# Filler matmuls on the tensor engine at start-up, in the opening and in the closing, and an earlier square root for the last batch item

A Trainium2 kernel in raw Bass, reviewed for correctness before it was run.

## The reference

~~~python
import numpy as np
import jax
import jax.numpy as jnp
def _softmax(x, axis=-1):
    return jax.nn.softmax(x, axis=axis)
def _gelu(x):
    return jax.nn.gelu(x, approximate=True)
def _silu(x):
    return jax.nn.silu(x)
def _sigmoid(x):
    return jax.nn.sigmoid(x)
def _layernorm(x, axis=-1, eps=1e-05):
    m = jnp.mean(x, axis=axis, keepdims=True)
    v = jnp.var(x, axis=axis, keepdims=True)
    return (x - m) / jnp.sqrt(v + eps)
def _scatter_add(tgt, idx, src, axis=0):
    return tgt.at[idx].add(src)
def _segment_sum(src, seg, n):
    return jax.ops.segment_sum(src, seg, n)
kernel_name = 'mk_xattn_seq_d2_seqx_r4_a3666f'
def setup_inputs(seed: int=0):
    np.random.seed(seed)
    _w = jnp.asarray
    def _rec_inputs():
        import jax
        import jax.numpy as jnp
        _rk = jax.random.key(seed)
        x = -0.0002928 + 1 * jax.random.normal(jax.random.fold_in(_rk, 1), (32, 128, 512), jnp.float32)
        _lenS = 128 - jax.random.randint(jax.random.fold_in(_rk, 7), (32,), 0, max(1, 128 // 4) + 1, jnp.int32)
        _lenS2 = 128 - jax.random.randint(jax.random.fold_in(_rk, 8), (32,), 0, max(1, 128 // 4) + 1, jnp.int32)
        _ctx_2048P = jax.random.normal(jax.random.fold_in(_rk, 11), (32, 16, 512), jnp.float32)
        _ctx_2048c = jax.random.dirichlet(jax.random.fold_in(_rk, 511), 0.3 * jnp.ones((16,), jnp.float32), (32, 128))
        _ctx_2048t = jnp.einsum('bsk,bkd->bsd', _ctx_2048c, _ctx_2048P)
        _ctx_2048t = _ctx_2048t * jax.lax.rsqrt(jnp.mean(jnp.square(_ctx_2048t)) + 1e-12) * 0.953939
        ctx_2048 = -1.39393e-06 + 0.999914 * (_ctx_2048t + 0.3 * jax.random.normal(jax.random.fold_in(_rk, 611), (32, 128, 512), jnp.float32))
        return (x, ctx_2048)
    x, ctx_2048 = _rec_inputs()
    def _L0_xattn_setup():
        import jax, jax.numpy as jnp
        import numpy as np
        EPS = 1e-05
        def _inorm(x):
            m = jnp.mean(x, axis=-1, keepdims=True)
            v = jnp.var(x, axis=-1, keepdims=True)
            return (x - m) * jax.lax.rsqrt(v + EPS)
        def _conv1x1(W, b, x):
            return jnp.einsum('oc,bct->bot', W, x) + b[None, :, None]
        key = jax.random.key(seed)
        ks = jax.random.split(key, 10)
        B, C, T = (4, 128, 512)
        s = 1.0 / np.sqrt(C)
        return {'x_c': jax.random.normal(ks[0], (B, C, T), jnp.float32), 'x_s': jax.random.normal(ks[1], (B, C, T), jnp.float32), 'Wn': jax.random.normal(ks[2], (C, C), jnp.float32) * s, 'bn': jax.random.normal(ks[3], (C,), jnp.float32) * s, 'Wm': jax.random.normal(ks[4], (C, C), jnp.float32) * s, 'bm': jax.random.normal(ks[5], (C,), jnp.float32) * s, 'Wl': jax.random.normal(ks[6], (C, C), jnp.float32) * s, 'bl': jax.random.normal(ks[7], (C,), jnp.float32) * s, 'Wo': jax.random.normal(ks[8], (C, C), jnp.float32) * s, 'bo': jax.random.normal(ks[9], (C,), jnp.float32) * s}
    _L0_xattn_all = _L0_xattn_setup()
    _L0_xattn_in = {k: v for k, v in _L0_xattn_all.items() if k in ('Wn', 'bn', 'Wm', 'bm', 'Wl', 'bl', 'Wo', 'bo')}
    del _L0_xattn_all
    def _L1_xattn_setup():
        import jax, jax.numpy as jnp
        import numpy as np
        E, H, L, B = (512, 32, 256, 4)
        S = E // H
        DM, DD = (32, 64)
        def _ln(x, w, b, eps=1e-05):
            m = x.mean(-1, keepdims=True)
            v = ((x - m) ** 2).mean(-1, keepdims=True)
            return (x - m) / jnp.sqrt(v + eps) * w + b
        def _block(x, state, ln1_w, ln1_b, ln2_w, ln2_b, maa_x, maa_w1, maa_w2, maa_stack, time_decay, td_w1, td_w2, u, Wr, Wk, Wv, Wg, Wo, gn_w, gn_b, ffn_maa_k, ffn_maa_r, Wfk, Wfr, Wfv):
            b, l, e = x.shape
            h = u.shape[0]
            s_ = e // h
            xa = _ln(x, ln1_w, ln1_b)
            sx = jnp.concatenate([state[:, 1:2] - xa[:, :1], xa[:, :-1] - xa[:, 1:]], axis=1)
            xxx = jnp.tanh((xa + sx * maa_x) @ maa_w1).reshape(b, l, 5, DM)
            xxx = jnp.einsum('blfd,fde->blfe', xxx, maa_w2)
            xm = xa[:, :, None] + sx[:, :, None] * (maa_stack + xxx)
            xk, xw, xv, xr, xg = (xm[:, :, j] for j in range(5))
            w = jnp.exp(-jnp.exp(time_decay + jnp.tanh(xw @ td_w1) @ td_w2)).reshape(b, l, h, s_)
            r = (xr @ Wr.T).reshape(b, l, h, s_)
            k = (xk @ Wk.T).reshape(b, l, h, s_)
            v = (xv @ Wv.T).reshape(b, l, h, s_)
            g = jax.nn.silu(xg @ Wg.T)
            s0 = state[:, 2:2 + s_].reshape(b, h, s_, s_)
            def step(s, rkvw):
                r_t, k_t, v_t, w_t = rkvw
                a = k_t[..., :, None] * v_t[..., None, :]
                out = jnp.einsum('bhi,bhij->bhj', r_t, u * a + s)
                s = a + w_t[..., :, None] * s
                return (s, out)
            rkvw = tuple((jnp.moveaxis(t, 1, 0) for t in (r, k, v, w)))
            _, out = jax.lax.scan(step, s0, rkvw)
            out = jnp.moveaxis(out, 0, 1).reshape(b, l, e)
            og = out.reshape(b, l, h, s_)
            m = og.mean(-1, keepdims=True)
            va = ((og - m) ** 2).mean(-1, keepdims=True)
            og = ((og - m) / jnp.sqrt(va + 1e-05)).reshape(b, l, e) * gn_w + gn_b
            x1 = x + og * g @ Wo.T
            xc = _ln(x1, ln2_w, ln2_b)
            sx2 = jnp.concatenate([state[:, 0:1] - xc[:, :1], xc[:, :-1] - xc[:, 1:]], axis=1)
            xk2 = xc + sx2 * ffn_maa_k
            xr2 = xc + sx2 * ffn_maa_r
            rr = jax.nn.sigmoid(xr2 @ Wfr.T)
            kk = jnp.square(jax.nn.relu(xk2 @ Wfk.T))
            return x1 + rr * (kk @ Wfv.T)
        key = jax.random.key(seed)
        ks = jax.random.split(key, 24)
        sc = 0.02
        d = {'x': jax.random.normal(ks[0], (B, L, E), jnp.float32), 'state': jax.random.normal(ks[1], (B, 2 + S, E), jnp.float32) * 0.1, 'ln1_w': jnp.ones((E,), jnp.float32), 'ln1_b': jnp.zeros((E,), jnp.float32), 'ln2_w': jnp.ones((E,), jnp.float32), 'ln2_b': jnp.zeros((E,), jnp.float32), 'maa_x': jax.random.normal(ks[2], (E,), jnp.float32) * 0.1, 'maa_w1': jax.random.normal(ks[3], (E, 5 * DM), jnp.float32) * sc, 'maa_w2': jax.random.normal(ks[4], (5, DM, E), jnp.float32) * sc, 'maa_stack': jax.random.normal(ks[5], (1, 5, E), jnp.float32) * 0.1, 'time_decay': jax.random.normal(ks[6], (E,), jnp.float32) * 0.5, 'td_w1': jax.random.normal(ks[7], (E, DD), jnp.float32) * sc, 'td_w2': jax.random.normal(ks[8], (DD, E), jnp.float32) * sc, 'u': jax.random.normal(ks[9], (H, S, 1), jnp.float32) * 0.1, 'Wr': jax.random.normal(ks[10], (E, E), jnp.float32) * sc, 'Wk': jax.random.normal(ks[11], (E, E), jnp.float32) * sc, 'Wv': jax.random.normal(ks[12], (E, E), jnp.float32) * sc, 'Wg': jax.random.normal(ks[13], (E, E), jnp.float32) * sc, 'Wo': jax.random.normal(ks[14], (E, E), jnp.float32) * sc, 'gn_w': jnp.ones((E,), jnp.float32), 'gn_b': jnp.zeros((E,), jnp.float32), 'ffn_maa_k': jax.random.normal(ks[15], (E,), jnp.float32) * 0.1, 'ffn_maa_r': jax.random.normal(ks[16], (E,), jnp.float32) * 0.1, 'Wfk': jax.random.normal(ks[17], (E, E), jnp.float32) * sc, 'Wfr': jax.random.normal(ks[18], (E, E), jnp.float32) * sc, 'Wfv': jax.random.normal(ks[19], (E, E), jnp.float32) * sc}
        return d
    _L1_xattn_all = _L1_xattn_setup()
    _L1_xattn_in = {k: v for k, v in _L1_xattn_all.items() if k in ('ln1_w', 'ln1_b', 'ln2_w', 'ln2_b', 'maa_x', 'maa_w1', 'maa_w2', 'maa_stack', 'time_decay', 'td_w1', 'td_w2', 'u', 'Wr', 'Wk', 'Wv', 'Wg', 'Wo', 'gn_w', 'gn_b', 'ffn_maa_k', 'ffn_maa_r', 'Wfk', 'Wfr', 'Wfv')}
    del _L1_xattn_all
    return {'x': x, 'ctx_2048': ctx_2048, 'L0_xattn_Wn': _L0_xattn_in['Wn'], 'L0_xattn_bn': _L0_xattn_in['bn'], 'L0_xattn_Wm': _L0_xattn_in['Wm'], 'L0_xattn_bm': _L0_xattn_in['bm'], 'L0_xattn_Wl': _L0_xattn_in['Wl'], 'L0_xattn_bl': _L0_xattn_in['bl'], 'L0_xattn_Wo': _L0_xattn_in['Wo'], 'L0_xattn_bo': _L0_xattn_in['bo'], 'L1_xattn_ln1_w': _L1_xattn_in['ln1_w'], 'L1_xattn_ln1_b': _L1_xattn_in['ln1_b'], 'L1_xattn_ln2_w': _L1_xattn_in['ln2_w'], 'L1_xattn_ln2_b': _L1_xattn_in['ln2_b'], 'L1_xattn_maa_x': _L1_xattn_in['maa_x'], 'L1_xattn_maa_w1': _L1_xattn_in['maa_w1'], 'L1_xattn_maa_w2': _L1_xattn_in['maa_w2'], 'L1_xattn_maa_stack': _L1_xattn_in['maa_stack'], 'L1_xattn_time_decay': _L1_xattn_in['time_decay'], 'L1_xattn_td_w1': _L1_xattn_in['td_w1'], 'L1_xattn_td_w2': _L1_xattn_in['td_w2'], 'L1_xattn_u': _L1_xattn_in['u'], 'L1_xattn_Wr': _L1_xattn_in['Wr'], 'L1_xattn_Wk': _L1_xattn_in['Wk'], 'L1_xattn_Wv': _L1_xattn_in['Wv'], 'L1_xattn_Wg': _L1_xattn_in['Wg'], 'L1_xattn_Wo': _L1_xattn_in['Wo'], 'L1_xattn_gn_w': _L1_xattn_in['gn_w'], 'L1_xattn_gn_b': _L1_xattn_in['gn_b'], 'L1_xattn_ffn_maa_k': _L1_xattn_in['ffn_maa_k'], 'L1_xattn_ffn_maa_r': _L1_xattn_in['ffn_maa_r'], 'L1_xattn_Wfk': _L1_xattn_in['Wfk'], 'L1_xattn_Wfr': _L1_xattn_in['Wfr'], 'L1_xattn_Wfv': _L1_xattn_in['Wfv']}
def reference(x, ctx_2048, L0_xattn_Wn, L0_xattn_bn, L0_xattn_Wm, L0_xattn_bm, L0_xattn_Wl, L0_xattn_bl, L0_xattn_Wo, L0_xattn_bo, L1_xattn_ln1_w, L1_xattn_ln1_b, L1_xattn_ln2_w, L1_xattn_ln2_b, L1_xattn_maa_x, L1_xattn_maa_w1, L1_xattn_maa_w2, L1_xattn_maa_stack, L1_xattn_time_decay, L1_xattn_td_w1, L1_xattn_td_w2, L1_xattn_u, L1_xattn_Wr, L1_xattn_Wk, L1_xattn_Wv, L1_xattn_Wg, L1_xattn_Wo, L1_xattn_gn_w, L1_xattn_gn_b, L1_xattn_ffn_maa_k, L1_xattn_ffn_maa_r, L1_xattn_Wfk, L1_xattn_Wfr, L1_xattn_Wfv):
    import jax
    import jax.numpy as jnp
    def _L0_xattn_ref(x_c, x_s, Wn, bn, Wm, bm, Wl, bl, Wo, bo):
        import jax, jax.numpy as jnp
        import numpy as np
        EPS = 1e-05
        def _inorm(x):
            m = jnp.mean(x, axis=-1, keepdims=True)
            v = jnp.var(x, axis=-1, keepdims=True)
            return (x - m) * jax.lax.rsqrt(v + EPS)
        def _conv1x1(W, b, x):
            return jnp.einsum('oc,bct->bot', W, x) + b[None, :, None]
        Mn = _conv1x1(Wn, bn, _inorm(x_c))
        Mm = _conv1x1(Wm, bm, _inorm(x_s))
        A = jax.nn.softmax(jnp.einsum('bct,bcs->bts', Mn, Mm), axis=-1)
        Ml = _conv1x1(Wl, bl, x_s)
        Mo = jnp.einsum('bcs,bts->bct', Ml, A)
        return _conv1x1(Wo, bo, Mo) + x_c
    def _L1_xattn_ref(x, state, ln1_w, ln1_b, ln2_w, ln2_b, maa_x, maa_w1, maa_w2, maa_stack, time_decay, td_w1, td_w2, u, Wr, Wk, Wv, Wg, Wo, gn_w, gn_b, ffn_maa_k, ffn_maa_r, Wfk, Wfr, Wfv):
        import jax, jax.numpy as jnp
        import numpy as np
        E, H, L, B = (512, 32, 256, 4)
        S = E // H
        DM, DD = (32, 64)
        def _ln(x, w, b, eps=1e-05):
            m = x.mean(-1, keepdims=True)
            v = ((x - m) ** 2).mean(-1, keepdims=True)
            return (x - m) / jnp.sqrt(v + eps) * w + b
        def _block(x, state, ln1_w, ln1_b, ln2_w, ln2_b, maa_x, maa_w1, maa_w2, maa_stack, time_decay, td_w1, td_w2, u, Wr, Wk, Wv, Wg, Wo, gn_w, gn_b, ffn_maa_k, ffn_maa_r, Wfk, Wfr, Wfv):
            b, l, e = x.shape
            h = u.shape[0]
            s_ = e // h
            xa = _ln(x, ln1_w, ln1_b)
            sx = jnp.concatenate([state[:, 1:2] - xa[:, :1], xa[:, :-1] - xa[:, 1:]], axis=1)
            xxx = jnp.tanh((xa + sx * maa_x) @ maa_w1).reshape(b, l, 5, DM)
            xxx = jnp.einsum('blfd,fde->blfe', xxx, maa_w2)
            xm = xa[:, :, None] + sx[:, :, None] * (maa_stack + xxx)
            xk, xw, xv, xr, xg = (xm[:, :, j] for j in range(5))
            w = jnp.exp(-jnp.exp(time_decay + jnp.tanh(xw @ td_w1) @ td_w2)).reshape(b, l, h, s_)
            r = (xr @ Wr.T).reshape(b, l, h, s_)
            k = (xk @ Wk.T).reshape(b, l, h, s_)
            v = (xv @ Wv.T).reshape(b, l, h, s_)
            g = jax.nn.silu(xg @ Wg.T)
            s0 = state[:, 2:2 + s_].reshape(b, h, s_, s_)
            def step(s, rkvw):
                r_t, k_t, v_t, w_t = rkvw
                a = k_t[..., :, None] * v_t[..., None, :]
                out = jnp.einsum('bhi,bhij->bhj', r_t, u * a + s)
                s = a + w_t[..., :, None] * s
                return (s, out)
            rkvw = tuple((jnp.moveaxis(t, 1, 0) for t in (r, k, v, w)))
            _, out = jax.lax.scan(step, s0, rkvw)
            out = jnp.moveaxis(out, 0, 1).reshape(b, l, e)
            og = out.reshape(b, l, h, s_)
            m = og.mean(-1, keepdims=True)
            va = ((og - m) ** 2).mean(-1, keepdims=True)
            og = ((og - m) / jnp.sqrt(va + 1e-05)).reshape(b, l, e) * gn_w + gn_b
            x1 = x + og * g @ Wo.T
            xc = _ln(x1, ln2_w, ln2_b)
            sx2 = jnp.concatenate([state[:, 0:1] - xc[:, :1], xc[:, :-1] - xc[:, 1:]], axis=1)
            xk2 = xc + sx2 * ffn_maa_k
            xr2 = xc + sx2 * ffn_maa_r
            rr = jax.nn.sigmoid(xr2 @ Wfr.T)
            kk = jnp.square(jax.nn.relu(xk2 @ Wfk.T))
            return x1 + rr * (kk @ Wfv.T)
        return _block(x, state, ln1_w, ln1_b, ln2_w, ln2_b, maa_x, maa_w1, maa_w2, maa_stack, time_decay, td_w1, td_w2, u, Wr, Wk, Wv, Wg, Wo, gn_w, gn_b, ffn_maa_k, ffn_maa_r, Wfk, Wfr, Wfv)
    x = _L0_xattn_ref(x, ctx_2048, L0_xattn_Wn, L0_xattn_bn, L0_xattn_Wm, L0_xattn_bm, L0_xattn_Wl, L0_xattn_bl, L0_xattn_Wo, L0_xattn_bo)
    x = _L1_xattn_ref(x, ctx_2048, L1_xattn_ln1_w, L1_xattn_ln1_b, L1_xattn_ln2_w, L1_xattn_ln2_b, L1_xattn_maa_x, L1_xattn_maa_w1, L1_xattn_maa_w2, L1_xattn_maa_stack, L1_xattn_time_decay, L1_xattn_td_w1, L1_xattn_td_w2, L1_xattn_u, L1_xattn_Wr, L1_xattn_Wk, L1_xattn_Wv, L1_xattn_Wg, L1_xattn_Wo, L1_xattn_gn_w, L1_xattn_gn_b, L1_xattn_ffn_maa_k, L1_xattn_ffn_maa_r, L1_xattn_Wfk, L1_xattn_Wfr, L1_xattn_Wfv)
    return x
_drawn_inputs = setup_inputs
def setup_inputs(seed=0):
    import zlib
    import numpy as np
    out = dict(_drawn_inputs(seed))
    spreads = {'L1_xattn_ln1_w': (1.0, 0.2),
     'L1_xattn_ln1_b': (0.0, 0.448),
     'L1_xattn_ln2_w': (1.0, 0.6),
     'L1_xattn_ln2_b': (0.0, 0.8),
     'L1_xattn_gn_w': (1.0, 0.6),
     'L1_xattn_gn_b': (0.0, 0.8)}
    factors = {'L0_xattn_bm': 8.0,
     'L1_xattn_maa_x': 8.0,
     'L1_xattn_maa_w1': 4.756,
     'L1_xattn_maa_w2': 4.708,
     'L1_xattn_td_w1': 8.0,
     'L1_xattn_td_w2': 8.0,
     'L1_xattn_u': 5.056,
     'L1_xattn_ffn_maa_k': 8.0,
     'L1_xattn_ffn_maa_r': 8.0,
     'L1_xattn_Wfr': 6.67}
    for name, (base, spread) in spreads.items():
        noise = np.random.default_rng([zlib.crc32(name.encode()), seed]).standard_normal(out[name].shape)
        drawn = base * np.exp(spread * noise) if base else spread * noise
        out[name] = jnp.asarray(drawn.astype(out[name].dtype))
    for name, factor in factors.items():
        out[name] = (out[name] * factor).astype(out[name].dtype)
    return out
~~~

## The kernel before

This version passed the check below.

Parts that the change does not touch are left out, as marked.

~~~python
from contextlib import ExitStack
import concourse.bass as bass
from concourse import mybir
F32 = mybir.dt.float32
ALU = mybir.AluOpType
ACT = mybir.ActivationFunctionType
X = mybir.AxisListType.X
NB = 32
P = 128
E = 512
C = E // P
HS = 16
H = E // HS
HC = H // C
UJ = 16
U = C
WJ = 8
V = 2 * U
T2 = P // 2
CONSTS = 14
LAGS = 5
FIRST, LAST = 5, NB - 1
DM = 32
DD = 64
EPS = 1e-5
MIX = "kwvrg"
ORDER = "vwkrg"
COLS = {"ln1_w": 0, "ln1_b": 4, "ln2_w": 8, "ln2_b": 12, "maa_x": 16, "time_decay": 20,
        "ffn_maa_k": 24, "ffn_maa_r": 28, "u": 32, "maa_stack": 36, "bn": 56, "bm": 57, "bl": 58, "bo": 59,
        "gn_w": 60, "gn_b": 64}
NPAR = 68
BIG = ["Wv", "Wk", "Wr", "Wg", "Wo", "Wfk", "Wfr", "Wfv"]
# ... lines 33 to 50 left out
FRONT_JOBS = [(j, int(lag)) for j, lag in (x.split(":") for x in (
    "O:1 Rp:2 V:0 G:2 Tx:1 Mn:0 Mm:0 W1:1 S0:0 Wt:1 S1:0 S2:0 Mv:1 Mw:1 S3:0 Mk:1 Mr:1 Mg:1 Vp:1 "
    "D1:1 Kp:1 T0:0 T1:0 T2:0 D2:1 E2:1 T3:0").split())]
BACK_JOBS = [(j, int(lag)) for j, lag in (x.split(":") for x in (
    "Tx2:4 FK:4 C:3 C2:3 FR:4 FV:4 Tg:3 Wo:3").split())]
FRONT_BANKS, BACK_BANKS, SUM_BANK, O_BANK = [0, 1, 2, 3], [6, 7], 4, 5
def build(nc, x_c, x_s, state, params, att_w, big_w, maa_w1, maa_w2, td_w1, td_w2, out, v_dram):
    with ExitStack() as ctx:
        def sb(name, shape):
            return ctx.enter_context(nc.sbuf_tensor(name, shape, F32))
        def sem(name):
            return ctx.enter_context(nc.semaphore(name))
        bank = [ctx.enter_context(nc.psum_tensor(f"bank{i}", [P, E], F32)) for i in range(8)]
# ... lines 64 to 75 left out
        W = {name: sb(name, [P, C, E]) for name in BIG}
# ... lines 77 to 117 left out
        A = sb("A", [P, 2, UJ, P])
        S = sb("S", [P, UJ, T2])
# ... lines 120 to 221 left out
        def bank_free(job, n):
            jobs, banks, q = ring_of(job)
            s = n + jobs[q][1]
            while True:
# ... lines 226 to 233 left out
                before = s - lag
                if s >= 0 and not 0 <= before < NB:
                    continue
                return steps.sem, steps.count(label, before)
        block = ctx.enter_context(nc.Block())
        @block.sync
        def _(sp):
# ... lines 241 to 262 left out
            def load_st0(n, p):
                v0 = held(sp, regs[0], pool_tail.count("xc20", n - 2))
                sp.wait_ge(pool_tail.sem, v0)
                sp.dma_start(st0[:, p, :], of(state, n)[:, ST0:ST0 + C]).then_inc(st0_loaded[p], 16)
            def load_vrep(n, p, v):
# ... lines 268 to 377 left out
        def _(eng):
            po = nc.gpsimd
            regs = [eng.alloc_register(f"pool_wait{i}") for i in range(3)]
            po.memset(ident[:, :], 0.0).then_inc(pool_const, 1)
            po.memset(head_rep[:, :], 1.0).then_inc(pool_const, 1)
            po.memset(slide[:, :], 0.0).then_inc(pool_const, 1)
            po.memset(mhalf[:, :], -0.5).then_inc(pool_const, 1)
            po.memset(wrep[:, :, :, 0], 0.0).then_inc(pool_const, 1)
            eng.wait_ge(pool_const, 5)
            po.affine_select(out=ident[:, :], in_=ident[:, :], compare_op=ALU.not_equal, fill=1.0, base=0,
                             pattern=[[-1, P]], channel_multiplier=1).then_inc(pool_const, 1)
            rep = head_rep[:, :].rearrange("p (h j) -> p h j", j=HS)
            po.affine_select(out=rep, in_=rep, compare_op=ALU.is_ge, fill=0.0, base=0,
                             pattern=[[-HS, HC], [0, HS]], channel_multiplier=1).then_inc(pool_const, 1)
            eng.wait_ge(pool_const, 7)
            po.affine_select(out=rep, in_=rep, compare_op=ALU.is_ge, fill=0.0, base=HS - 1,
                             pattern=[[HS, HC], [0, HS]], channel_multiplier=-1).then_inc(pool_const, 1)
            eng.wait_ge(pool_const, 8)
            po.tensor_copy(slide[:, 3 * HC:4 * HC], rep[:, :, 0]).then_inc(pool_const, 1)
            def mix_factors():
                eng.wait_ge(setup_loaded[0], 32)
                gn = par[:, COLS["gn_w"]:COLS["gn_w"] + 2 * C].rearrange("p (k c) -> p k c", k=2)
                po.tensor_scalar(gnh[:, :, :], gn, 0.5, None, ALU.mult).then_inc(pool_const, 1)
                ln = par[:, COLS["ln2_w"]:COLS["ln2_w"] + 2 * C].rearrange("p (k c) -> p k c", k=2)
                for i, name in enumerate(("ffn_maa_k", "ffn_maa_r")):
                    mix = par[:, COLS[name]:COLS[name] + C].unsqueeze(1).broadcast_to([P, 2, C])
                    po.tensor_tensor(prev[:, i, :, :], ln, mix, ALU.mult).then_inc(pool_const, 1)
                eng.wait_ge(pool_const, 12)
                for i in range(2):
                    po.tensor_tensor(here[:, i, :, :], ln, prev[:, i, :, :], ALU.subtract).then_inc(pool_const, 1)
            def rstd_of(rs, var, var_sem, var_count, own, label, n):
                v0 = held(eng, regs[0], var_count)
# ... lines 410 to 417 left out
            def tail_hrs(n, m, p):
                if n < NB - 1:
                    rstd_of(hrs[:, :], hvar[:, :], dve_tail.sem, dve_tail.count("var", n), pool_tail, "hve", n)
                else:
                    eng.wait_ge(dve_tail.sem, dve_tail.count("var", n))
                    po.tensor_scalar(hrs[:, :], hvar[:, :], EPS, None, ALU.add).then_inc(pool_tail.sem, 2)
            def tail_rstd(n, m, p):
                rstd_of(rstd2[:, :], mv2[:, 1:2], dve_tail.sem, dve_tail.count("ag", n), pool_tail, "ve", n)
            def mid_xa0(n, m, p):
                v0 = held(eng, regs[0], 16 * (m + 1))
# ... lines 428 to 456 left out
            def tail_xc20(n, m, p):
# ... lines 458 to 462 left out
                po.tensor_tensor(xp2[:, :, :, 0], st0[:, p, :].unsqueeze(1).broadcast_to([P, 2, C]), mix,
                                 ALU.mult).then_inc(pool_tail.sem, 1)
            def fin_out(n, m, p):
                if n < NB - 1:
                    eng.wait_ge(dve_fin.sem, dve_fin.count("y", n))
                    po.tensor_tensor(rr[:, :], rr[:, :], x1[:, :], ALU.add).then_inc(pool_fin.sem, 1)
# ... lines 469 to 610 left out
        def _(eng):
            ve_ = nc.vector
            regs = [eng.alloc_register("vector_wait")]
            def fold_wo():
                eng.wait_ge(setup_loaded[0], 32)
                eng.wait_ge(pe_setup, 2)
                ve_.tensor_copy(wolT[:, :], bank[0][:, 0:P]).then_inc(dve_setup, 1)
                ve_.tensor_tensor(bo2[:, :], bank[1][:, 0:1], col("bo", 0), ALU.add).then_inc(dve_setup, 1)
                eng.wait_ge(dve_setup, 2)
            def minus_mean(nm, mean, rs, pool, pool_label, own, n):
# ... lines 621 to 633 left out
            def att_max(n, m, p, t):
                eng.wait_ge(pe_att.sem, pe_att.count(f"S{t}", n))
                ve_.tensor_reduce(nmax[:, t:t + 1], bank_of(f"S{t}")[:, :], X, ALU.max,
                                  negate=True).then_inc(dve_att.sem, 1)
            def att_rinv(n, m, p, t):
                eng.wait_ge(act_att.sem, act_att.count(f"p{t}", n))
# ... lines 640 to 758 left out
            def tail_gn(n, m, p):
                eng.wait_ge(pe_tail.sem, pe_tail.count("To", n))
                if n == NB - 1:
                    eng.wait_ge(last_sd, 1)
                    ve_.reciprocal(hrs[:, :], hrs[:, :]).then_inc(last_rs, 1)
                    eng.wait_ge(last_rs, 1)
                else:
                    eng.wait_ge(pool_tail.sem, pool_tail.count("hrs", n))
                ve_.tensor_tensor(heads(oc[:, :]), heads(bank[O_BANK][:, :]), over_head(hrs[:, :]),
                                  ALU.mult).then_inc(dve_tail.sem, 1)
            def tail_gate(n, m, p):
                if n == NB - 1:
                    eng.wait_ge(dve_mid.sem, dve_mid.count("g", n))
                eng.wait_ge(act_tail.sem, act_tail.count("oT", n))
# ... lines 773 to 784 left out
            def tail_rstd(n, m, p):
                minus_mean(nmr2[:, :], mv2[:, 0:1], rstd2[:, :], pool_tail, "rs", dve_tail, n)
            def tail_mix(n, m, p, i):
                eng.wait_ge(pool_tail.sem, pool_tail.count("xc20", n))
                dst, label = ((xk2, "xk"), (xr2, "xr"))[i]
                if n == NB - 1:
                    eng.wait_ge(last_tx, 1)
                    for c in range(C):
                        last = ve_.tensor_scalar(xp2[:, i, c, 1:P + 1], bank[SUM_BANK][:, c * P:(c + 1) * P],
                                                 prev[:, i, 0, c:c + 1], prev[:, i, 1, c:c + 1], ALU.mult, ALU.add)
                    last.then_inc(last_xp, 1)
# ... lines 796 to 798 left out
            def fin_y(n, m, p):
                eng.wait_ge(act_fin.sem, act_fin.count("rr", n))
                if n < NB - 1:
                    eng.wait_ge(pe_fin.sem, pe_fin.count("FV", n))
                    ve_.tensor_tensor(rr[:, :], bank_of("FV")[:, :], rr[:, :], ALU.mult).then_inc(dve_fin.sem, 1)
                else:
                    for half in range(2):
# ... lines 806 to 808 left out
                        else:
                            eng.wait_ge(pe_fin.sem, pe_fin.count("FV", n))
                        ve_.tensor_tensor(rr[:, y], (bank_of("FV"), bank[O_BANK])[half][:, y], rr[:, y], ALU.mult).then_inc(last_y, 1)
                        eng.wait_ge(last_y, half + 1)
                        ve_.tensor_tensor(rr[:, y], rr[:, y], x1[:, y], ALU.add).then_inc(last_out, 1)
# ... lines 814 to 1243 left out
        def _(eng):
            sc = nc.scalar
            eng.wait_ge(pool_const, 4)
            sc.activation(early[:, :], mhalf[:, 0:1], ACT.Exp)
            eng.wait_ge(setup_loaded[0], 32)
            eng.wait_ge(pool_const, 9)
            def head_scale():
                for c in range(C):
# ... lines 1252 to 1298 left out
            def mid_bias(n, m, p, f):
                eng.wait_ge(pe_mid.sem, pe_mid.count(f"M{f}", n))
                for c in range(C):
                    ps = bank_of(f"M{f}")[:, c * P:(c + 1) * P]
                    last = sc.activation(ps, ps, ACT.Identity, bias=col("maa_stack", c, MIX.index(f)))
                last.then_inc(act_mix.sem, 1)
            def mid_v(n, m, p):
# ... lines 1306 to 1323 left out
            def mid_ez(n, m, p):
                eng.wait_ge(pe_mid.sem, pe_mid.count("D2", n))
                eng.wait_ge(pool_ez2.sem, pool_ez2.count("e2", n - 1))
                eng.wait_ge(dve_pre.sem, dve_pre.count("kw", n - 1))
                eng.wait_ge(dve_pre.sem, dve_pre.count("rw", n - 1))
                for c in range(C):
                    ps = bank_of("D2" if c < 2 else "E2")
                    last = sc.activation(ez[:, c, :], ps[:, c % 2 * P:(c % 2 + 1) * P], ACT.Exp,
                                         bias=col("time_decay", c))
                last.then_inc(act_mid.sem, 1)
            def mid_w(n, m, p):
                eng.wait_ge(act_mid.sem, act_mid.count("ez", n))
                sc.activation(ez[:, :, :], ez[:, :, :], ACT.Exp, scale=-1.0).then_inc(act_mid.sem, 1)
            def decay(n, m, p, c):
                eng.wait_ge(pool_ez2.sem, pool_ez2.count("e2", n))
                eng.wait_ge(dve_scan.sem, dve_scan.count(f"s{c}", n - 1))
                sc.activation(wrep[:, c, :, 1:T2], ez2[:, c, 0:T2 - 1].unsqueeze(1).broadcast_to([P, WJ, T2 - 1]),
                              ACT.Copy).then_inc(act_decay.sem, 1)
            def mid_r(n, m, p):
                eng.wait_ge(pe_mid.sem, pe_mid.count("Rp", n))
                eng.wait_ge(pool_wkv.sem, pool_wkv.count("rk", n - 1))
                eng.wait_ge(pool_rk2.sem, pool_rk2.count("rk2", n - 1))
                eng.wait_ge(dve_pre.sem, dve_pre.count("rw", n - 1))
                sc.activation(rT[:, :, :], by_chunk(bank_of("Rp")[:, :]), ACT.Copy)
                eng.wait_ge(dve_read.sem, dve_read.count(f"q{U - 1}", n - 2))
                sc.activation(first(rt[:, p, :, :]), first(by_chunk(bank_of("Rp")[:, :])), ACT.Copy).then_inc(act_mid.sem, 1)
            def mid_th(n, m, p):
                eng.wait_ge(pe_mid.sem, pe_mid.count("G", n))
                eng.wait_ge(dve_tail.sem, dve_tail.count("og", n - 2))
                sc.activation(gT[:, p, :, :], by_chunk(bank_of("G")[:, :]), ACT.Tanh, scale=0.5).then_inc(act_mid.sem, 1)
            def tail_o4(n, m, p):
                eng.wait_ge(pe_wkv.sem, pe_wkv.count(f"r{U - 1}", n))
                eng.wait_ge(pe_tail.sem, pe_tail.count("Tx2", n - 1))
                sc.activation(o4, by_chunk(bank[SUM_BANK][:, :]), ACT.Copy).then_inc(act_tail.sem, 1)
            def tail_sq(n, m, p):
                eng.wait_ge(pe_tail.sem, pe_tail.count("To", n))
                sc.activation(sq[:, :], bank[O_BANK][:, :], ACT.Square, scale=0.25).then_inc(act_tail.sem, 1)
                if n == NB - 1:
                    sc.activation(nmax[:, 0:1], ident[:, 0:1], ACT.Sqrt)
            def last_root():
                eng.wait_ge(pool_tail.sem, pool_tail.count("hrs", NB - 1))
                sc.activation(hrs[:, :], hrs[:, :], ACT.Sqrt).then_inc(last_sd, 1)
            def tail_oT(n, m, p):
                if n == NB - 1:
                    last_root()
                if n == 0:
                    eng.wait_ge(pool_const, CONSTS)
                eng.wait_ge(pe_tail.sem, pe_tail.count("Tg", n))
                for c in range(C):
                    last = sc.activation(ogT[:, c, :], bank_of("Tg")[:, c * P:(c + 1) * P], ACT.Identity,
                                         bias=gnh[:, 1, c:c + 1], scale=gnh[:, 0, c:c + 1])
                last.then_inc(act_tail.sem, 1)
            def tail_xhat(n, m, p):
                eng.wait_ge(dve_tail.sem, dve_tail.count("nm", n))
                sc.activation(xhat2[:, :], x1[:, :], ACT.Identity, bias=nmr2[:, :],
                              scale=rstd2[:, :]).then_inc(act_tail.sem, 1)
            def tail_xc2(n, m, p, i):
                eng.wait_ge(pe_tail.sem, pe_tail.count("Tx2", n))
                eng.wait_ge(dve_tail.sem, dve_tail.count("xr2", n - 1))
                eng.wait_ge(pe_fin.sem, pe_fin.count(("FV", "FR")[i], n - 1))
                dst, label = ((xk2, "xk"), (xr2, "xr"))[i]
                for c in range(C):
                    ps = bank_of("Tx2")[:, c * P:(c + 1) * P]
                    last = sc.activation(dst[:, c, :], ps, ACT.Identity,
                                         bias=here[:, i, 1, c:c + 1], scale=here[:, i, 0, c:c + 1])
                    if n < NB - 1:
                        last = sc.activation(xp2[:, i, c, 1:P + 1], ps, ACT.Identity,
                                             bias=prev[:, i, 1, c:c + 1], scale=prev[:, i, 0, c:c + 1])
                last.then_inc(act_tail.sem, 1)
            def fin_kr(n, m, p):
                eng.wait_ge(pe_fin.sem, pe_fin.count("FV", n - 1))
                if n < NB - 1:
                    eng.wait_ge(pe_tail.sem, pe_tail.count("FK", n))
                    sc.activation(kk[:, :, :], by_chunk(bank_of("FK")[:, :]), ACT.Relu).then_inc(act_fin.sem, 1)
            def fin_kk(n, m, p):
                if n < NB - 1:
                    eng.wait_ge(act_fin.sem, act_fin.count("kr", n))
                    sc.activation(kk[:, :, :], kk[:, :, :], ACT.Square).then_inc(act_fin.sem, 1)
                else:
                    for c in range(C - 1):
                        eng.wait_ge(last_fk, c + 1)
                        sc.activation(ogT[:, c, :], bank[c][:, 0:P], ACT.Relu).then_inc(last_kr, 1)
                        eng.wait_ge(last_kr, c + 1)
                        sc.activation(ogT[:, c, :], ogT[:, c, :], ACT.Square).then_inc(last_kk, 1)
                    eng.wait_ge(pe_tail.sem, pe_tail.count("FK", n))
                    sc.activation(ogT[:, C - 1, :], bank[C - 1][:, 0:P], ACT.Relu).then_inc(act_fin.sem, 1)
                    eng.wait_ge(act_fin.sem, act_fin.count("kr", n))
                    sc.activation(ogT[:, C - 1, :], ogT[:, C - 1, :], ACT.Square).then_inc(act_fin.sem, 1)
# ... lines 1412 to 1418 left out
            def fin_store(n, m, p):
                if n < NB - 1:
                    eng.wait_ge(pool_fin.sem, pool_fin.count("out", n))
                    eng.dma_start(out[n], rr[:, :]).then_inc(out_stored, 16)
# ... lines 1423 to 1739 left out
                decay(*at(31), 3)
                fin_kr(*at(29))
                tail_o4(*at(30))
                tail_sq(*at(30))
                fin_kk(*at(29))
                fin_rr(*at(29))
                fin_rs(*at(29))
                tail_oT(*at(30))
                tail_xhat(*at(30))
                tail_xc2(*at(30), 0)
                fin_store(*at(29))
                tail_xc2(*at(30), 1)
                mid_th(*at(31))
                fin_kr(*at(30))
                fin_kk(*at(30))
                tail_o4(*at(31))
                tail_sq(*at(31))
                fin_rr(*at(30))
                fin_rs(*at(30))
                tail_oT(*at(31))
                fin_store(*at(30))
                tail_xhat(*at(31))
                tail_xc2(*at(31), 0)
                tail_xc2(*at(31), 1)
                fin_kr(*at(31))
                fin_kk(*at(31))
                fin_rr(*at(31))
                fin_rs(*at(31))
                fin_store(*at(31))
            opening()
            run(step)
            closing()
            eng.wait_ge(out_stored, 16 * (NB + 1))
        @block.tensor
        def _(eng):
            pe = nc.tensor
            eng.wait_ge(setup_loaded[0], 32)
            pe.matmul(bank[0][:, 0:P], attw[:, 2, :], attw[:, 3, :], start=True, stop=True).then_inc(pe_setup, 1)
            pe.matmul(bank[1][:, 0:1], attw[:, 3, :], col("bl", 0), start=True, stop=True).then_inc(pe_setup, 1)
            eng.wait_ge(dve_setup, 2)
            eng.wait_ge(pool_const, 9)
            def proj_T(job, w, src):
                ps = bank_of(job)
                for o in range(C):
                    for c in range(C):
                        last = pe.matmul(ps[:, o * P:(o + 1) * P], w[:, c, o * P:(o + 1) * P], src[:, c, :],
                                         start=(c == 0), stop=(c == C - 1))
                return last
            def proj_N(job, w, src):
                for c in range(C):
                    last = pe.matmul(bank_of(job)[:, :], src[:, c, :], w[:, c, :], start=(c == 0), stop=(c == C - 1))
                return last
            def transposes(job, src):
                for c in range(C):
                    last = pe.transpose(bank_of(job)[:, c * P:(c + 1) * P], src(c), ident[:, :])
                return last
            def att_M(n, m, p, i):
                job, src, label = (("Mn", xn, "xn"), ("Mm", yn, "yn"))[i]
                eng.wait_ge(act_att.sem, act_att.count(label, n))
                eng.wait_ge(*bank_free(job, n))
                pe.matmul(bank_of(job)[:, :], attw[:, i, :], src, start=True, stop=True).then_inc(pe_att.sem, 1)
            def att_V(n, m, p):
                eng.wait_ge(x_loaded[p], 32 * (m + 1))
                eng.wait_ge(*bank_free("V", n))
                for c in range(C):
                    last = pe.matmul(bank_of("V")[:, c * P:(c + 1) * P], xs[:, p, c * P:(c + 1) * P], wolT[:, :],
                                     start=True, stop=True)
                last.then_inc(pe_att.sem, 1)
            def att_S(n, m, p, t):
                eng.wait_ge(act_att.sem, act_att.count("Mm", n))
                eng.wait_ge(*bank_free(f"S{t}", n))
                pe.matmul(bank_of(f"S{t}")[:, :], Mn[:, t * P:(t + 1) * P], Mm,
                          start=True, stop=True).then_inc(pe_att.sem, 1)
            def att_T(n, m, p, c):
                eng.wait_ge(act_att.sem, act_att.count("n3", n))
                eng.wait_ge(*bank_free(f"T{c}", n))
                transposes(f"T{c}", lambda t: prob[:, t, c * P:(c + 1) * P]).then_inc(pe_att.sem, 1)
            def att_O(n, m, p):
                eng.wait_ge(act_att.sem, act_att.count("v", n))
                eng.wait_ge(*bank_free("O", n))
                for c in range(C):
                    eng.wait_ge(act_att.sem, act_att.count(f"T{c}", n))
                    last = pe.matmul(bank_of("O")[:, :], v_att[:, c, :], probT[:, c, :],
                                     start=(c == 0), stop=(c == C - 1))
                last.then_inc(pe_att.sem, 1)
# ... lines 1825 to 1828 left out
            def mid_W1(n, m, p):
# ... lines 1830 to 1833 left out
                for c in range(C):
                    last = pe.matmul(bank_of("W1")[:, 0:5 * DM], xx[:, c, :], w1[:, c, :],
                                     start=(c == 0), stop=(c == C - 1))
                last.then_inc(pe_mid.sem, 1)
            def mid_Wt(n, m, p):
                eng.wait_ge(act_mid.sem, act_mid.count("tn", n))
                eng.wait_ge(*bank_free("Wt", n))
                pe.transpose(bank_of("Wt")[:, 0:P], txn[:, 0:P], ident[:, :])
                pe.transpose(bank_of("Wt")[0:3 * DM, P:2 * P], txn[:, 2 * DM:5 * DM], ident[:, :]).then_inc(pe_mid.sem, 1)
            def mid_M(n, m, p, fs):
                eng.wait_ge(act_mid.sem, act_mid.count("tx", n))
                for f in fs:
                    eng.wait_ge(*bank_free(f"M{f}", n))
                for c in range(C):
                    for f in fs:
                        i = MIX.index(f)
                        w, x_ = (w2g[2 * DM:3 * DM, :], txg[2 * DM:3 * DM, :]) if f == "g" else \
                            (w2[DM * i:DM * i + DM, :], tx[DM * i:DM * i + DM, :])
                        last = pe.matmul(bank_of(f"M{f}")[:, c * P:(c + 1) * P], w[:, c * P:(c + 1) * P], x_,
                                         start=True, stop=True)
                        if c == C - 1:
                            last.then_inc(pe_mid.sem, 1)
# ... lines 1856 to 1865 left out
            def mid_D1(n, m, p):
                eng.wait_ge(pool_mid.sem, pool_mid.count("fw", n))
                eng.wait_ge(*bank_free("D1", n))
                for c in range(C):
                    last = pe.matmul(bank_of("D1")[:, 0:P], tw1[:, c, :], xf_of("w")[:, c, :],
                                     start=(c == 0), stop=(c == C - 1))
                last.then_inc(pe_mid.sem, 1)
            def mid_D2(n, m, p):
# ... lines 1874 to 1876 left out
                for c in range(2):
                    pe.matmul(bank_of("D2")[:, c * P:(c + 1) * P], tw2[0:DD, c, :], dt[0:DD, :],
                              start=True, stop=True)
                    last = pe.matmul(bank_of("E2")[:, c * P:(c + 1) * P], tw2[DD:P, c, :], dt[DD:P, :],
                                     start=True, stop=True)
                last.then_inc(pe_mid.sem, 1)
            def wkv_sum(n, m, p, u):
# ... lines 1884 to 1887 left out
                for g in range(4):
                    last = pe.matmul(bank[SUM_BANK][32 * g:32 * g + 32, :], ones, A[:, u % 2, g:UJ:4, :],
                                     start=(u == 0), stop=(u == C - 1))
                last.then_inc(pe_wkv.sem, 1)
            def tail_C(n, m, p):
# ... lines 1893 to 1896 left out
                for c in range(C):
                    last = pe.matmul(bank_of("C")[:, c * P:(c + 1) * P], head_u[:, c, :], rku[:, c, :],
                                     start=True, stop=True)
                last.then_inc(pe_tail.sem, 1)
            def tail_C2(n, m, p):
                eng.wait_ge(pool_rk2.sem, pool_rk2.count("rk2", n))
                eng.wait_ge(*bank_free("C2", n))
                pe.matmul(bank_of("C2")[:, 0:C * T2], head_rep[:, :], rk2[:, :, :].rearrange("p c m -> p (c m)"),
                          start=True, stop=True).then_inc(pe_tail.sem, 1)
            def tail_To(n, m, p):
                eng.wait_ge(act_tail.sem, act_tail.count("o4", n))
                eng.wait_ge(dve_tail.sem, dve_tail.count("o3", n - 1))
                o = bank[O_BANK][:, :].rearrange("t (c h k g) -> t k g c h", c=C, h=HC, k=4)
                for k in range(4):
                    pe.matmul(o[:, k], o4[:, k, :], ident[:, :], start=(k == 0), stop=False, is_transpose=True)
                eng.wait_ge(dve_tail.sem, dve_tail.count("ob", n))
                for c in range(C):
                    last = pe.matmul(bank[O_BANK][:, c * P:(c + 1) * P], bonus[:, c * P:(c + 1) * P], ident[:, :],
                                     start=False, stop=(c == C - 1), is_transpose=True)
                last.then_inc(pe_tail.sem, 1)
            def tail_Tg(n, m, p):
# ... lines 1918 to 1924 left out
            def tail_Tx2(n, m, p):
                eng.wait_ge(act_tail.sem, act_tail.count("xh", n))
                eng.wait_ge(*bank_free("Tx2", n))
                transposes("Tx2", lambda c: xhat2[:, c * P:(c + 1) * P]).then_inc(pe_tail.sem, 1)
                if n == NB - 1:
                    for c in range(C):
                        last = pe.transpose(bank[SUM_BANK][:, c * P:(c + 1) * P], xhat2[:, c * P:(c + 1) * P], ident[:, :])
                    last.then_inc(last_tx, 1)
            def tail_FK(n, m, p):
                eng.wait_ge(dve_tail.sem, dve_tail.count("xk2", n))
                eng.wait_ge(*bank_free("FK", n))
                if n < NB - 1:
                    proj_T("FK", W["Wfk"], xk2).then_inc(pe_tail.sem, 1)
                else:
                    for o in range(C):
                        for c in range(C):
                            last = pe.matmul(bank[o][:, 0:P], W["Wfk"][:, c, o * P:(o + 1) * P],
                                             xk2[:, c, :], start=(c == 0), stop=(c == C - 1))
                        last.then_inc(pe_tail.sem if o == C - 1 else last_fk, 1)
            def fin_FR(n, m, p):
                eng.wait_ge(dve_tail.sem, dve_tail.count("xr2", n))
                eng.wait_ge(*bank_free("FR", n))
                proj_N("FR", W["Wfr"], xr2).then_inc(pe_fin.sem, 1)
            def fin_FV(n, m, p):
                if n < NB - 1:
                    eng.wait_ge(act_fin.sem, act_fin.count("kk", n))
                    eng.wait_ge(*bank_free("FV", n))
                    proj_N("FV", W["Wfv"], kk).then_inc(pe_fin.sem, 1)
                else:
                    eng.wait_ge(*bank_free("FV", n))
                    for half in range(2):
                        col2 = slice(half * E // 2, (half + 1) * E // 2)
                        for c in range(C):
                            if half == 0 and c < C - 1:
                                eng.wait_ge(last_kk, c + 1)
                            elif half == 0:
                                eng.wait_ge(act_fin.sem, act_fin.count("kk", n))
                            last = pe.matmul((bank_of("FV"), bank[O_BANK])[half][:, col2], ogT[:, c, :], W["Wfv"][:, c, col2],
                                             start=(c == 0), stop=(c == C - 1))
                        last.then_inc(pe_fin.sem if half else last_fv, 1)
            def opening():
                att_V(*at(0))
                att_M(*at(0), 0)
                att_M(*at(0), 1)
                att_S(*at(0), 0)
                att_S(*at(0), 1)
                att_S(*at(0), 2)
                att_S(*at(0), 3)
                att_T(*at(0), 0)
                att_T(*at(0), 1)
                att_T(*at(0), 2)
                att_T(*at(0), 3)
                att_O(*at(0))
                att_V(*at(1))
                mid_Tx(*at(0))
                att_M(*at(1), 0)
                att_M(*at(1), 1)
                mid_W1(*at(0))
                att_S(*at(1), 0)
                mid_Wt(*at(0))
                att_S(*at(1), 1)
                att_S(*at(1), 2)
                mid_M(*at(0), "vw")
                att_S(*at(1), 3)
                mid_M(*at(0), "krg")
                mid_P(*at(0), "v", "Vp", "Wv")
                mid_D1(*at(0))
                mid_P(*at(0), "k", "Kp", "Wk")
                att_T(*at(1), 0)
                att_T(*at(1), 1)
                mid_D2(*at(0))
                att_T(*at(1), 2)
                att_T(*at(1), 3)
                att_O(*at(1))
                att_V(*at(2))
                mid_P(*at(0), "r", "Rp", "Wr")
                mid_P(*at(0), "g", "G", "Wg")
                mid_Tx(*at(1))
                att_M(*at(2), 0)
                att_M(*at(2), 1)
                mid_W1(*at(1))
                mid_Wt(*at(1))
                att_S(*at(2), 0)
                att_S(*at(2), 1)
                att_S(*at(2), 2)
                mid_M(*at(1), "vw")
                tail_C(*at(0))
                tail_C2(*at(0))
                att_S(*at(2), 3)
                wkv_sum(*at(0), 0)
                mid_M(*at(1), "krg")
                mid_P(*at(1), "v", "Vp", "Wv")
# ... lines 2017 to 2129 left out
            def closing():
# ... lines 2131 to 2178 left out
                mid_Wt(*at(31))
                wkv_sum(*at(30), 0)
                mid_M(*at(31), "vw")
                fin_FV(*at(28))
                tail_Tg(*at(29))
                mid_M(*at(31), "krg")
                mid_P(*at(31), "v", "Vp", "Wv")
                mid_D1(*at(31))
                wkv_sum(*at(30), 1)
                mid_P(*at(31), "k", "Kp", "Wk")
                tail_Wo(*at(29))
                mid_D2(*at(31))
                wkv_sum(*at(30), 2)
                tail_Tx2(*at(29))
                mid_P(*at(31), "r", "Rp", "Wr")
                tail_FK(*at(29))
                wkv_sum(*at(30), 3)
                tail_C(*at(30))
                tail_C2(*at(30))
                tail_To(*at(30))
                fin_FR(*at(29))
                wkv_sum(*at(31), 0)
                fin_FV(*at(29))
                tail_Tg(*at(30))
                wkv_sum(*at(31), 1)
                tail_Wo(*at(30))
                mid_P(*at(31), "g", "G", "Wg")
                tail_Tx2(*at(30))
                wkv_sum(*at(31), 2)
                tail_FK(*at(30))
                tail_C(*at(31))
                tail_C2(*at(31))
                wkv_sum(*at(31), 3)
                fin_FR(*at(30))
                tail_To(*at(31))
                fin_FV(*at(30))
                tail_Tg(*at(31))
                tail_Wo(*at(31))
                tail_Tx2(*at(31))
                tail_FK(*at(31))
                fin_FR(*at(31))
                fin_FV(*at(31))
            opening()
            run(step)
            closing()
def kernel(**inputs):
    import numpy as np
    import concourse.bacc as bacc
    from concourse.bass_utils import run_bass_kernel_spmd
    a = {k.replace("_xattn_", "_"): np.asarray(v) for k, v in inputs.items()}
    def chunked(w):
        return np.ascontiguousarray(w.reshape(C, P, -1).transpose(1, 0, 2))
    def column(v):
        return v.reshape(C, P).T
    ctx = a["ctx_2048"]
    one = lambda v: v.reshape(P, 1)
    u = a["L1_u"].reshape(E)
    params = np.concatenate(
        [column(a["L1_" + k]) for k in ("ln1_w", "ln1_b", "ln2_w", "ln2_b", "maa_x", "time_decay",
                                         "ffn_maa_k", "ffn_maa_r")]
        + [column(u)] + [column(a["L1_maa_stack"][0, f]) for f in range(5)]
        + [one(a["L0_" + k]) for k in ("bn", "bm", "bl", "bo")]
        + [column(a["L1_gn_w"]), column(a["L1_gn_b"])], axis=1)
    rows = ctx[:, 0:2, :].reshape(NB, 2, C, P).transpose(0, 3, 1, 2).reshape(NB, P, 2 * C)
    s0 = ctx[:, 2:2 + HS, :].reshape(NB, C, P, HS).transpose(0, 2, 1, 3).reshape(NB, P, C * HS)
    arrays = {
        "x_c": a["x"],
        "x_s": ctx,
        "state": np.concatenate([rows, s0], axis=2),
        "params": params,
        "att_w": np.stack([a["L0_Wn"].T, a["L0_Wm"].T, a["L0_Wl"], a["L0_Wo"].T], axis=1),
        "big_w": np.stack([chunked(a["L1_" + k].T) for k in BIG]),
        "maa_w1": chunked(a["L1_maa_w1"]),
        "maa_w2": a["L1_maa_w2"].reshape(5 * DM, E),
        "td_w1": chunked(np.concatenate([a["L1_td_w1"]] * 2, axis=1)),
        "td_w2": a["L1_td_w2"].reshape(DD, 2, 2, P).transpose(1, 0, 2, 3).reshape(P, 2, P),
# ... lines 2255 to 2257 left out
    args = [nc.dram_tensor(k, v.shape, mybir.dt.from_np(v.dtype), kind="ExternalInput").ap()
            for k, v in arrays.items()]
    args.append(nc.dram_tensor("out", (NB, P, E), F32, kind="ExternalOutput").ap())
    args.append(nc.dram_tensor("v_dram", (2, E, P), F32).ap())
# ... lines 2262 to 2265 left out
~~~

## The change

The change keeps the PE array's clock from dropping while the pipeline fills and drains. `keep_busy` issues matmuls of `ident` by `ident` into a PSUM bank that no live job uses: `bank[O_BANK]` during start-up and the opening, `bank[0]` in the last tail. The first seven are issued while the weight loads are still in flight. For the last batch item the square root of the head variance moves from `tail_oT` into `tail_sq`, directly behind the dummy `Sqrt`, so that the vector engine receives its scale sooner.

~~~diff
--- before.py
+++ after.py
@@ -1359,14 +1359,11 @@
                 eng.wait_ge(pe_tail.sem, pe_tail.count("To", n))
                 sc.activation(sq[:, :], bank[O_BANK][:, :], ACT.Square, scale=0.25).then_inc(act_tail.sem, 1)
                 if n == NB - 1:
                     sc.activation(nmax[:, 0:1], ident[:, 0:1], ACT.Sqrt)
-            def last_root():
-                eng.wait_ge(pool_tail.sem, pool_tail.count("hrs", NB - 1))
-                sc.activation(hrs[:, :], hrs[:, :], ACT.Sqrt).then_inc(last_sd, 1)
+                    eng.wait_ge(pool_tail.sem, pool_tail.count("hrs", n))
+                    sc.activation(hrs[:, :], hrs[:, :], ACT.Sqrt).then_inc(last_sd, 1)
             def tail_oT(n, m, p):
-                if n == NB - 1:
-                    last_root()
                 if n == 0:
                     eng.wait_ge(pool_const, CONSTS)
                 eng.wait_ge(pe_tail.sem, pe_tail.count("Tg", n))
                 for c in range(C):
@@ -1772,8 +1769,13 @@
             eng.wait_ge(out_stored, 16 * (NB + 1))
         @block.tensor
         def _(eng):
             pe = nc.tensor
+            def keep_busy(ps, times):
+                for _ in range(times):
+                    pe.matmul(ps[:, 0:P], ident[:, :], ident[:, :], start=True, stop=True)
+            eng.wait_ge(pool_const, 4)
+            keep_busy(bank[O_BANK], 7)
             eng.wait_ge(setup_loaded[0], 32)
             pe.matmul(bank[0][:, 0:P], attw[:, 2, :], attw[:, 3, :], start=True, stop=True).then_inc(pe_setup, 1)
             pe.matmul(bank[1][:, 0:1], attw[:, 3, :], col("bl", 0), start=True, stop=True).then_inc(pe_setup, 1)
             eng.wait_ge(dve_setup, 2)
@@ -1963,21 +1965,27 @@
                                              start=(c == 0), stop=(c == C - 1))
                         last.then_inc(pe_fin.sem if half else last_fv, 1)
             def opening():
                 att_V(*at(0))
+                keep_busy(bank[O_BANK], 5)
                 att_M(*at(0), 0)
                 att_M(*at(0), 1)
+                keep_busy(bank[O_BANK], 2)
                 att_S(*at(0), 0)
                 att_S(*at(0), 1)
                 att_S(*at(0), 2)
+                keep_busy(bank[O_BANK], 6)
                 att_S(*at(0), 3)
+                keep_busy(bank[O_BANK], 13)
                 att_T(*at(0), 0)
                 att_T(*at(0), 1)
                 att_T(*at(0), 2)
                 att_T(*at(0), 3)
                 att_O(*at(0))
                 att_V(*at(1))
+                keep_busy(bank[O_BANK], 9)
                 mid_Tx(*at(0))
+                keep_busy(bank[O_BANK], 7)
                 att_M(*at(1), 0)
                 att_M(*at(1), 1)
                 mid_W1(*at(0))
                 att_S(*at(1), 0)
@@ -2211,11 +2219,15 @@
                 wkv_sum(*at(31), 3)
                 fin_FR(*at(30))
                 tail_To(*at(31))
                 fin_FV(*at(30))
+                keep_busy(bank[0], 4)
                 tail_Tg(*at(31))
+                keep_busy(bank[0], 9)
                 tail_Wo(*at(31))
+                keep_busy(bank[0], 12)
                 tail_Tx2(*at(31))
+                keep_busy(bank[0], 7)
                 tail_FK(*at(31))
                 fin_FR(*at(31))
                 fin_FV(*at(31))
             opening()
~~~

## The check

The check is the build for the chip, then a run in the instruction-level simulator with its race detector on. The run must end, and the outputs must be finite and agree with the reference within bounds. The ways it can end:

A. it passes
B. a data race: two accesses to the same memory (SBUF, PSUM or DRAM) that nothing orders, a PSUM bank conflict among them
C. a semaphore race: a wait that different increments can meet, or an increment or clear that is not ordered with a wait and can change what the wait sees
D. deadlock or hang: instructions wait on each other for ever, whether the build finds the cycle, the simulator stops, or the run times out
E. NaN or inf turns up in an output or on the way
F. wrong values: finite, but they differ from the reference by more than the check allows
G. a read of memory that was never written or still holds another tile's data, or an access out of bounds
H. the build refuses the kernel: no space, an operand or instruction that the hardware rules do not allow, or a check of the builder such as low-precision accumulation
I. the chip stops the program with an error

## The review, before the run

**Start-up filler (least trusted).** The tensor block now begins with `eng.wait_ge(pool_const, 4)` and `keep_busy(bank[O_BANK], 7)`. Each of the seven matmuls reads `ident[:, :]` twice, as stationary and as moving operand.

The increments of `pool_const` on the Pool engine run as follows:
- 1 is the memset of `ident`, 2 is `head_rep`, 3 is `slide`, 4 is `mhalf`, and 5 is `wrep[:, :, :, 0]`.
- Pool then waits for 5 and issues `po.affine_select(out=ident[:, :], in_=ident[:, :], ...)`, which rewrites `ident` in place and brings increment 6.

A count of 4 therefore orders the PE after the zeroing of `ident`, but not after the `affine_select`. In the other direction, Pool waits only on its own semaphore before that write. The seven matmuls increment nothing, so no edge leads from the PE's reads to Pool's write.

The two also overlap in time. Between counts 4 and 6 lie one small memset and the `affine_select` itself, while the PE starts seven fp32 matmuls at count 4. The products are never used, so the output would not show it, but it is an unordered read and write of the same SBUF bytes. The ACT engine also waits for 4, but it reads `mhalf`, which is not written again in the code shown. The old PE code used `ident` only after `eng.wait_ge(pool_const, 9)`.

**Fillers in the opening.** These stand behind that wait for 9, so `ident` is final. `bank[O_BANK]` is 5, outside `FRONT_BANKS`, `BACK_BANKS` and `SUM_BANK`. Its first consumers wait on `pe_tail` "To", and `tail_To` is issued later by the same engine. Written bits left by a filler are cleared by the `start=(k == 0)` transpose, the same situation as for every n ≥ 1. Safe.

**Fillers into `bank[0]` in the closing.** They have no `bank_free` wait.
- `fin_FV(30)`, just before the first group, waits for `act_fin` "kk" of 30. ACT issues that after `mid_th(31)`, so ACT's front-bank reads for item 31 are past.
- `tail_To(31)` waits for "o4" and "ob" of 31. Behind those stand the four `wkv_sum` calls of 31 and so the k, v, r and decay results.
- The one front consumer that the code shown does not prove to be past is the vector engine's "g" of 31, for which `tail_gate` waits separately. If banks go round the job list in order, G has bank 3. `bank_of` is not shown, so this is likely rather than proven.
- `tail_FK(31)` later writes `bank[0][:, 0:P]` from the same engine with `start=(c == 0)`, and ACT reads it only after `last_fk`. No filler follows FK. Safe.

**Moved square root.** `tail_sq(31)` now blocks ACT until Pool's "hrs" of 31, before `fin_rr(30)` and `fin_rs(30)`. Pool needs "var" of 31, which needs "sq", and that is incremented before the new wait. A cycle would need `fin_y(30)` ahead of the variance on the vector engine, or `fin_out(30)` ahead of `tail_hrs(31)` on Pool. Those lists are left out. ACT's order, with `fin_store(30)` after `tail_oT(31)`, suggests otherwise, so a small risk stays.

The chain over `hrs` is still Pool, ACT (`last_sd`), then the vector engine (`eng.wait_ge(last_sd, 1)`). `last_sd` is incremented once, as before.

**Other points.** The fillers add no semaphore increments, so no count shifts. Shapes are 128×128 within one bank. `ident` holds finite zeros at count 4, so no NaN is read. Numerics are unchanged.

Chances: A 14, B 73, C 2, D 7, E 1, F 1, G 1, H 1, I 0 (percent).

Forecast: B

## The result

The version failed with a data race.

~~~text
RaceCondition: Single-core race (core 0)
WRITE(ident) without proper synchronization with prior op READ(ident) which is PE instruction #7, but this WRITE is only synchronized with PE instructions through #0.
Prior Instruction I-13907 :  PE Matmult out=[dt.float32@bank5_set:[[512, 128], [1, 128]]] in=[dt.float32@ident_set:[[128, 128], [1, 128]], dt.float32@ident_set:[[128, 128], [1, 128]]] start_tensor_calc=True stop_tensor_calc=True tile_size=(128, 128) tile_position=(0, 0) 
Current Instruction I-1161 :  PL TensorScalarAffineSelect out=[dt.float32@ident_set:[[128, 128], [1, 128]]] in=[R[Pool_val_1065353216_1162], dt.float32@ident_set:[[128, 128], [1, 128]]] base=0 pattern=[[-1, 128]] channel_multiplier=1 compare_op=AluOpType.not_equal fill_value=nan  update:S[pool_const]++1
~~~

## The repair

A later version passed the same check. Against the failing version:

~~~diff
--- before.py
+++ after.py
@@ -1767,19 +1767,19 @@
             run(step)
             closing()
             eng.wait_ge(out_stored, 16 * (NB + 1))
         @block.tensor
         def _(eng):
             pe = nc.tensor
             def keep_busy(ps, times):
                 for _ in range(times):
                     pe.matmul(ps[:, 0:P], ident[:, :], ident[:, :], start=True, stop=True)
-            eng.wait_ge(pool_const, 4)
+            eng.wait_ge(pool_const, 6)
             keep_busy(bank[O_BANK], 7)
             eng.wait_ge(setup_loaded[0], 32)
             pe.matmul(bank[0][:, 0:P], attw[:, 2, :], attw[:, 3, :], start=True, stop=True).then_inc(pe_setup, 1)
             pe.matmul(bank[1][:, 0:1], attw[:, 3, :], col("bl", 0), start=True, stop=True).then_inc(pe_setup, 1)
             eng.wait_ge(dve_setup, 2)
             eng.wait_ge(pool_const, 9)
             def proj_T(job, w, src):
                 ps = bank_of(job)
                 for o in range(C):
~~~

## Why

**The fault.** The start-up filler in the tensor block waits for too small a count:

`eng.wait_ge(pool_const, 4)`
`keep_busy(bank[O_BANK], 7)`

Each filler is `pe.matmul(ps[:, 0:P], ident[:, :], ident[:, :], start=True, stop=True)`, so each reads `ident` as both operands.

On Pool, the first five increments of `pool_const` come from five memsets: `ident`, `head_rep`, `slide`, `mhalf` and the first column of `wrep`. Pool then runs `eng.wait_ge(pool_const, 5)` and issues `po.affine_select(out=ident[:, :], in_=ident[:, :], ...)`, which writes the ones of the diagonal into `ident` and brings increment 6.

A count of 4 means that the zeroing memset of `ident` and the next three memsets are done. It says nothing about the second write of `ident`. Count 5 would not have helped either, since that is the point from which Pool itself goes on to the write.

The other direction is open as well. Pool's only wait before that write is on `pool_const`, which only Pool raises in the code shown. The fillers carry no `then_inc`, and before that write Pool waits for no later increment of the PE either, so nothing tells it that they have read `ident`.

**The message.** In the simulated order the reads came first, so the tool reports a WRITE after a READ. The prior instruction is a PE Matmult with `bank5_set` as output and `ident_set` twice as input. `O_BANK` is 5, and the start-up fillers are the only PE reads of `ident` not behind `eng.wait_ge(pool_const, 9)`.

The current instruction is the `TensorScalarAffineSelect` on `ident`, with `pattern=[[-1, 128]]` and `compare_op=AluOpType.not_equal`. "PE instruction #7" agrees with seven fillers, though how the tool numbers instructions is not shown. "Only synchronized with PE instructions through #0" says that Pool had waited for nothing on the PE.

`fill_value=nan` in the message is not a NaN in the data. The fill comes from the register `Pool_val_1065353216_1162`, and 1065353216 is the bit pattern of fp32 1.0, the `fill=1.0` of the source.

**The repair.** One line changes: the wait becomes `eng.wait_ge(pool_const, 6)`. The sixth increment is attached to the `affine_select` of `ident`. The next one, on `rep`, is issued after it on the same in-order engine. The fillers now start after the last write of `ident` in the code shown, so the pair is ordered by a real dependency. This is a cure and does not merely quiet the check.

The repair leaves all else in the change as it was: the fillers in `opening()` and `closing()`, and the square root moved into `tail_sq`. Since that version passed, none of them fails the check, whether by a deadlock over the earlier wait for "hrs" or by a conflict on `bank[0]`.

**Not settled.** The runs do not show how far the reads and the write overlapped in time. They also do not show what the later start of the first fillers costs in clock warm-up.

## On a chip

The race would exist on a chip too, but by the code it should not change the output: the fillers would read zeros or a half-written identity, their products are never used, and `tail_To` opens bank 5 afresh with `start=(k == 0)`. This rests on the code and on the Trainium skill's page "PSUM — Partial Sum Buffer", by which a first matmul of a group clears the written-bits and overwrites. No run on a chip is shown.

## The review in hindsight

The forecast was right, in letter and in place. The deciding step was to number the increments of `pool_const` one by one and to see that `ident` is written twice, at 1 and at 6, so that 4 falls between the two. The second step was to check the reverse direction and find that the fillers increment nothing.

One sentence claimed more than was known: "The two also overlap in time." The report shows only that nothing orders the read and the write, and that the read came first in the simulated order. Overlap was not needed for the verdict.

The review left a small risk of deadlock on the moved square root because the Pool and vector lists are omitted. The later version passed with that move in place, which closes the point. It also means that no conflict on `bank[0]` was reported, though it does not show which bank "G" has.

## What to carry to other kernels

When one semaphore counts a series of set-up steps, number the increments and find the last write of the buffer about to be read; a tile that is zeroed and then modified in place is not ready before the count of its last modification. Work whose result is thrown away still reads its operands, so filler matmuls need the same ordering as real ones. If the reader and the writer are compute instructions on different engines and the writer waits, directly or through another engine, neither for an increment of the reader nor for a later one of the reader's engine, nothing holds the write back until the read is done, so the wait in front of the reader has to cover that write.
